# Final residual add: the first three chunks now go through a DRAM copy of x and an accumulating store, the other five keep the vector add

A Trainium2 kernel in raw Bass, reviewed for correctness before it was run.

## The reference

~~~python
import numpy as np
import jax
import jax.numpy as jnp
def _softmax(x, axis=-1):
    return jax.nn.softmax(x, axis=axis)
def _gelu(x):
    return jax.nn.gelu(x, approximate=True)
def _silu(x):
    return jax.nn.silu(x)
def _sigmoid(x):
    return jax.nn.sigmoid(x)
def _layernorm(x, axis=-1, eps=1e-05):
    m = jnp.mean(x, axis=axis, keepdims=True)
    v = jnp.var(x, axis=axis, keepdims=True)
    return (x - m) / jnp.sqrt(v + eps)
def _scatter_add(tgt, idx, src, axis=0):
    return tgt.at[idx].add(src)
def _segment_sum(src, seg, n):
    return jax.ops.segment_sum(src, seg, n)
kernel_name = 'mk_recurrent_d1_jaxref_r8_073b31'
def setup_inputs(seed: int=0):
    np.random.seed(seed)
    _w = jnp.asarray
    def _L0_attn_setup():
        import jax, jax.numpy as jnp
        import numpy as np
        D_MODEL = 256
        NHEAD = 16
        LN_EPS = 1e-05
        key = jax.random.key(seed)
        ks = jax.random.split(key, 6)
        scale = 1.0 / np.sqrt(D_MODEL)
        return {'x': jax.random.normal(ks[0], (4, 512, D_MODEL), dtype=jnp.float32), 'Wq': jax.random.normal(ks[1], (D_MODEL, D_MODEL), dtype=jnp.float32) * scale, 'Wv': jax.random.normal(ks[2], (D_MODEL, D_MODEL), dtype=jnp.float32) * scale, 'Wg': jax.random.normal(ks[3], (D_MODEL, D_MODEL), dtype=jnp.float32) * scale, 'Wo': jax.random.normal(ks[4], (D_MODEL, D_MODEL), dtype=jnp.float32) * scale, 'beta': jnp.full((NHEAD,), -0.2, dtype=jnp.float32), 'ln_g': jnp.ones((D_MODEL,), dtype=jnp.float32), 'ln_b': jnp.zeros((D_MODEL,), dtype=jnp.float32)}
    _L0_attn_in = _L0_attn_setup()
    def _L0_ffn_setup():
        import jax, jax.numpy as jnp
        import numpy as np
        NUM_EXPERTS = 8
        TOP_K = 2
        key = jax.random.key(seed)
        ks = jax.random.split(key, 5)
        B, L, D, H = (2, 256, 256, 512)
        return {'layer_input': jax.random.normal(ks[0], (B, L, D), jnp.float32), 'router_weight': jax.random.normal(ks[1], (NUM_EXPERTS, D), jnp.float32) * 0.02, 'w_in': jax.random.normal(ks[2], (NUM_EXPERTS, 2 * H, D), jnp.float32) * 0.02, 'w_out': jax.random.normal(ks[3], (NUM_EXPERTS, D, H), jnp.float32) * 0.02, 'bias': jax.random.normal(ks[4], (D,), jnp.float32) * 0.02}
    _L0_ffn_in = _L0_ffn_setup()
    _d = {'L0_attn_x': _L0_attn_in['x'], 'L0_attn_Wq': _L0_attn_in['Wq'], 'L0_attn_Wv': _L0_attn_in['Wv'], 'L0_attn_Wg': _L0_attn_in['Wg'], 'L0_attn_Wo': _L0_attn_in['Wo'], 'L0_attn_beta': _L0_attn_in['beta'], 'L0_attn_ln_g': _L0_attn_in['ln_g'], 'L0_attn_ln_b': _L0_attn_in['ln_b'], 'L0_ffn_router_weight': _L0_ffn_in['router_weight'], 'L0_ffn_w_in': _L0_ffn_in['w_in'], 'L0_ffn_w_out': _L0_ffn_in['w_out'], 'L0_ffn_bias': _L0_ffn_in['bias']}
    _x0 = _d['L0_attn_x']
    _d['L0_attn_x'] = jax.random.normal(jax.random.fold_in(jax.random.key(seed), 1), (8, 512, 256), dtype=_x0.dtype)
    del _x0
    return _d
def reference(L0_attn_x, L0_attn_Wq, L0_attn_Wv, L0_attn_Wg, L0_attn_Wo, L0_attn_beta, L0_attn_ln_g, L0_attn_ln_b, L0_ffn_router_weight, L0_ffn_w_in, L0_ffn_w_out, L0_ffn_bias):
    def _L0_attn_ref(x, Wq, Wv, Wg, Wo, beta, ln_g, ln_b):
        import jax, jax.numpy as jnp
        import numpy as np
        D_MODEL = 256
        NHEAD = 16
        LN_EPS = 1e-05
        B, S, D = x.shape
        H = NHEAD
        Dh = D // H
        q = (x @ Wq).reshape(B, S, H, Dh)
        v = (x @ Wv).reshape(B, S, H, Dh)
        lam = jax.nn.sigmoid(beta)[None, :, None]
        v_t = jnp.moveaxis(v, 1, 0)
        def step(prev, vt):
            new = lam * prev + vt
            return (new, new)
        _, rest = jax.lax.scan(step, v_t[0], v_t[1:])
        states = jnp.concatenate([v_t[:1], rest], axis=0)
        states = jnp.moveaxis(states, 0, 1)
        y = (q * states).reshape(B, S, D)
        mu = jnp.mean(y, axis=-1, keepdims=True)
        var = jnp.var(y, axis=-1, keepdims=True)
        y = (y - mu) * jax.lax.rsqrt(var + LN_EPS) * ln_g + ln_b
        gate = jax.nn.silu(x @ Wg)
        y = y * gate
        return y @ Wo
    def _L0_ffn_ref(layer_input, router_weight, w_in, w_out, bias):
        import jax, jax.numpy as jnp
        import numpy as np
        NUM_EXPERTS = 8
        TOP_K = 2
        B, L, D = layer_input.shape
        x = layer_input.reshape(-1, D)
        T = x.shape[0]
        logits = (x @ router_weight.T).astype(jnp.float32)
        top_vals, top_idx = jax.lax.top_k(logits, TOP_K)
        top_gates = jax.nn.softmax(top_vals, axis=1).astype(x.dtype)
        dense_gates = jnp.zeros((T, NUM_EXPERTS), x.dtype)
        dense_gates = dense_gates.at[jnp.arange(T)[:, None], top_idx].set(top_gates)
        def expert_step(acc, ew):
            wi, wo, g = ew
            h = x @ wi.T
            a, b = jnp.split(h, 2, axis=-1)
            o = jax.nn.silu(a) * b @ wo.T
            return (acc + g[:, None] * o, None)
        acc, _ = jax.lax.scan(expert_step, jnp.zeros_like(x), (w_in, w_out, dense_gates.T))
        return acc.reshape(B, L, D) + bias
    x = L0_attn_x
    xn = _layernorm(x, axis=-1)
    s = _L0_attn_ref(xn, L0_attn_Wq, L0_attn_Wv, L0_attn_Wg, L0_attn_Wo, L0_attn_beta, L0_attn_ln_g, L0_attn_ln_b)
    g = _silu(_L0_ffn_ref(xn, L0_ffn_router_weight, L0_ffn_w_in, L0_ffn_w_out, L0_ffn_bias))
    x = x + s * g
    return x
_drawn_inputs = setup_inputs
def setup_inputs(seed=0):
    import zlib
    import numpy as np
    out = dict(_drawn_inputs(seed))
    spreads = {'L0_attn_beta': (-0.20000000298023224, 0.6),
     'L0_attn_ln_g': (1.0, 0.6),
     'L0_attn_ln_b': (0.0, 0.8)}
    factors = {'L0_attn_Wq': 6.976,
     'L0_attn_Wv': 6.883,
     'L0_attn_Wg': 7.312,
     'L0_attn_Wo': 6.877,
     'L0_ffn_router_weight': 8.0,
     'L0_ffn_w_in': 8.0,
     'L0_ffn_w_out': 8.0,
     'L0_ffn_bias': 37.82}
    for name, (base, spread) in spreads.items():
        noise = np.random.default_rng([zlib.crc32(name.encode()), seed]).standard_normal(out[name].shape)
        drawn = base * np.exp(spread * noise) if base else spread * noise
        out[name] = jnp.asarray(drawn.astype(out[name].dtype))
    for name, factor in factors.items():
        out[name] = (out[name] * factor).astype(out[name].dtype)
    return out
~~~

## The kernel before

This version passed the check below.

Parts that the change does not touch are left out, as marked.

~~~python
from contextlib import ExitStack
import numpy as np
import concourse.bass as bass
from concourse import mybir
F32, F16, I32 = mybir.dt.float32, mybir.dt.float16, mybir.dt.int32
ALU, ACT, AX = mybir.AluOpType, mybir.ActivationFunctionType, mybir.AxisListType
P = 128
B, S, D = 8, 512, 256
T = B * S
NT = T // P
KD = D // P
TPC = S // P
CH = B
NH = 16
E, HID, TOPK = 8, 512, 2
KH = HID // P
BLOCK = 256
SB = BLOCK // P
PAIRS = TOPK * T // BLOCK
SINGLES = E - 1
BLOCKS = PAIRS + SINGLES
UNIT_ROWS = P
LIST = PAIRS + E
REGION = T + BLOCK
SLOTS = E * REGION + BLOCK
META = 4
ROW = D + META
EW = KD * 2 * HID + KH * D
W_CHUNKS = CH - 2
PIECES = 4
PIECE = E * EW // (W_CHUNKS * PIECES)
STAGES = 4
X_EARLY = 7
AHEAD = 4
GROUPS = 2
GT = NT // GROUPS
GC = CH // GROUPS
WSCALE = 16.0
EPS = 1e-5
MASKED = -3.0e38
ROWS_OUT = T + P
N_SCATTERS = TOPK * NT
SCATTERS_FIRST = 14
SCATTERS_EACH = 8
def repeat(eng, peeled, end, stride, body):
    for i in range(0, peeled, stride):
        body(i)
    with eng.Fori(peeled, end - stride + 1, stride) as i:
        body(i)
def units(b):
    return SB if not isinstance(b, int) or b < PAIRS else 1
def scatters_before(b, i):
    if not isinstance(b, int):
        return b if i == 0 else b - 1
    return sum(units(a) for a in range(i, b, 2))
def scatters_other(b, i):
    if not isinstance(b, int):
        return b if i == 0 else b + 1
    return sum(units(a) for a in range(1 - i, b, 2))
def build(nc, x, wq, wv, wg, wo, beta, ln_g, ln_b, router, w_exp, bias, out):
    ctx = ExitStack()
    with ctx:
        def sb(name, shape, dt=F32):
            return ctx.enter_context(nc.sbuf_tensor(name, shape, dt))
        def sem(name):
            return ctx.enter_context(nc.semaphore(name))
        slots_dram = nc.dram_tensor("slots_dram", (SLOTS, ROW), F32).ap()
        y_dram = nc.dram_tensor("y_dram", (ROWS_OUT, D), F32).ap()
        w_raw = sb("w_raw", [P, E * EW])
        w_hi = w_raw[:, 0:E * EW // 2].bitcast(F16)
        w_lo = w_raw[:, E * EW // 2:E * EW].bitcast(F16)
        xst = w_raw[:, E * EW - NT * D:E * EW].rearrange("p (t d) -> p t d", d=D)
        rows_raw = sb("rows_raw", [P, NT * ROW])
        rows = rows_raw[:, :].rearrange("p (t r) -> p t r", r=ROW)
        xs_raw = sb("xs_raw", [P, NT * D])
        xnT = xs_raw[:, :].bitcast(F16).rearrange("p (c q n) -> p c q n", c=CH, q=2 * KD)
        s_all = xs_raw[:, :].rearrange("p (t d) -> p t d", d=D)
        WORK = 5 * KD * S + STAGES * PIECE
        work = sb("work", [P, WORK])
        at = [0]
        def part(raw, words):
            at[0] += words
            return raw[:, at[0] - words:at[0]]
        def recurrence_buffers(raw):
            n = KD * S
            return (part(raw, n).rearrange("p (m n) -> p m n", m=KD),
                    part(raw, n).rearrange("p (m n) -> p m n", m=KD),
                    part(raw, n // 2).bitcast(F16).rearrange("p (m n) -> p m n", m=KD),
                    part(raw, n // 2).bitcast(F16).rearrange("p (m n) -> p m n", m=KD))
        z = part(work, KD * S).rearrange("p (j d) -> p j d", d=D)
        gate = part(work, KD * S).rearrange("p (m n) -> p m n", m=KD)
        x_early = work[:, at[0]:WORK].rearrange("p (t d) -> p t d", d=D)
        early_buffers = recurrence_buffers(work)
# ... lines 94 to 115 left out
        at[0] = 0
        res = [part(w_raw, TPC * D).rearrange("p (t d) -> p t d", t=TPC) for _ in range(CH)]
        x_late = part(w_raw, (CH - X_EARLY) * TPC * D).rearrange("p (t d) -> p t d", d=D)
        assert at[0] <= E * EW
# ... lines 120 to 160 left out
        stat = [sb(f"stat{i}", [P, 3, TPC]) for i in range(AHEAD)]
        pad_row = sb("pad_row", [1, E], I32)
        blk_e = sb("blk_e", [P, BLOCKS])
        blk_off = sb("blk_off", [1, BLOCKS], I32)
        blk_row = sb("blk_row", [1, BLOCKS], I32)
        pos_i = [sb(f"pos_i{c}", [P, NT], I32) for c in range(TOPK)]
        bankA, bankB, bankC, bankD = [
            ctx.enter_context(nc.psum_tensor(f"bank{n}", [P, 2, 512], F32)) for n in "ABCD"]
        AB = [bankA, bankB]
        logits_ps = bankD[:, 0, 0:NT * E].rearrange("p (t e) -> p t e", t=NT)
        rank_ps = bankD[:, 1, 0:E * NT].rearrange("p (g e t) -> p g e t", g=GROUPS, e=E)
        total_ps = bankD[:, 1, E * NT:2 * E * NT].rearrange("p (g e t) -> p g e t", g=GROUPS, e=E)
        slots_ps = [bankD[:, i, :].rearrange("p (k n) -> p k n", k=KD) for i in range(2)]
        def gt_ps(i):
            return AB[i][:, 0, :].rearrange("p (m n) -> p m n", m=KH)
        def flat(a):
            return a.rearrange("p m n -> p (m n)")
        first_slots_ps = [bankB[:, i, :].rearrange("p (k n) -> p k n", k=KD) for i in range(2)]
        def slots_ps_of(b, i):
            return first_slots_ps[i] if isinstance(b, int) and b < 2 else slots_ps[i]
        x_loaded = [sem(f"x_loaded{i}") for i in range(2)]
        rt_loaded, wat_loaded, cols_loaded, y_started = map(
            sem, ("rt_loaded", "wat_loaded", "cols_loaded", "y_started"))
        wst_loaded = [sem(f"wst_loaded{i}") for i in range(STAGES)]
        consts, pool_step = sem("consts"), sem("pool_step")
        rt_hi, rt_split = sem("rt_hi"), sem("rt_split")
        lam_th, lam_ready = sem("lam_th"), sem("lam_ready")
        wat_hi_ready, wat_lo_ready = sem("wat_hi_ready"), sem("wat_lo_ready")
        bn_done, x_var, x_rstd, x_norm = map(sem, ("bn_done", "x_var", "x_rstd", "x_norm"))
        xt_ps, xt_hi_ready, xt_lo_ready = map(sem, ("xt_ps", "xt_hi_ready", "xt_lo_ready"))
        logits_done, route_step, chosen_ready, ranks_done = map(
            sem, ("logits_done", "route_step", "chosen_ready", "ranks_done"))
        tops_ready, th_ready, routed = map(sem, ("tops_ready", "th_ready", "routed"))
        blocks_ready, rows_scattered, pads_filled = map(
            sem, ("blocks_ready", "rows_scattered", "pads_filled"))
        v_ps, q_ps, g_ps, yt_ps, zt_ps, o_ps = map(
            sem, ("v_ps", "q_ps", "g_ps", "yt_ps", "zt_ps", "o_ps"))
        states_ready, prod_ready, ybn_done, y_var, y_rstd, z_ready = map(
            sem, ("states_ready", "prod_ready", "ybn_done", "y_var", "y_rstd", "z_ready"))
        w_ready, gate_ready, p_ready, p_hi_ready, p_lo_ready, s_ready = map(
            sem, ("w_ready", "gate_ready", "p_ready", "p_hi_ready", "p_lo_ready", "s_ready"))
        w_hi_ready, w_lo_ready = sem("w_hi_ready"), sem("w_lo_ready")
        x_early_loaded, x_late_loaded = sem("x_early_loaded"), sem("x_late_loaded")
        slot_loaded = [sem(f"slot_loaded{i}") for i in range(2)]
        slot_t_ps, slot_hi_ready, slot_lo_ready, h_ps, y_ps, y_sb = map(
            sem, ("slot_t_ps", "slot_hi_ready", "slot_lo_ready", "h_ps", "y_ps", "y_sb"))
        sil_ready, g_ready, g_hi_ready, g_split = map(
            sem, ("sil_ready", "g_ready", "g_hi_ready", "g_split"))
        one_h_ps, one_sil, one_g, one_gt_ps, one_g_hi, one_split = map(
            sem, ("one_h_ps", "one_sil", "one_g", "one_gt_ps", "one_g_hi", "one_split"))
        meta_ready, one_meta_loaded, one_meta_ready, dest_ready = map(
            sem, ("meta_ready", "one_meta_loaded", "one_meta_ready", "dest_ready"))
        y_scattered = [sem(f"y_scattered{i}") for i in range(2)]
        y_loaded = [sem(f"y_loaded{c}") for c in range(CH)]
        moe_silu, gated, dve_added = map(sem, ("moe_silu", "gated", "dve_added"))
        stored = sem("stored")
        x_v = x.rearrange("(t p) d -> p t d", p=P)
        out_v = out.rearrange("(t p) d -> p t d", p=P)
        y_v = y_dram.rearrange("(t p) d -> p t d", p=P)
        slots_v = slots_dram.rearrange("(n p) r -> p n r", p=P)
        w_exp_v = w_exp.rearrange("p (n w) -> p n w", w=PIECE)
        block = ctx.enter_context(nc.Block())
        @block.sync
        def _(sp):
            def load_x(g):
                for i in range(2):
                    if not isinstance(g, int) or g >= 2:
                        sp.wait_ge(x_loaded[i], g * 8)
                    sp.dma_start(xst[:, bass.ds(g * TPC + i * TPC, TPC), :],
                                 x_v[:, bass.ds(g * TPC + i * TPC, TPC), :]).then_inc(x_loaded[i], 16)
            repeat(sp, 2, CH, 2, load_x)
            def load_w(c):
                for i in range(PIECES):
                    if not isinstance(c, int) or c * PIECES + i >= STAGES:
                        sp.wait_ge(w_lo_ready, c * PIECES + (i + 1 - STAGES))
                    sp.dma_start(wst[:, i % STAGES, :], w_exp_v[:, bass.ds(c * PIECES + i, 1), :].rearrange(
                        "p a w -> p (a w)")).then_inc(wst_loaded[i % STAGES], 16)
            for c in range(3):
                load_w(c)
            sp.wait_ge(blocks_ready, 1)
            no_tokens = fill32[:, :].unsqueeze(1).to_broadcast([P, SB, ROW])
            sp.dma_start(slots_v[:, E * REGION // P:, :], no_tokens).then_inc(pads_filled, 16)
            for e in range(E):
                row = sp.value_load(pad_row[0:1, e:e + 1], min_val=0, max_val=SLOTS - BLOCK)
                sp.dma_start(slots_dram[bass.ds(row, BLOCK), :].rearrange("(s p) r -> p s r", p=P),
                             no_tokens).then_inc(pads_filled, 16)
            with sp.Fori(3, W_CHUNKS) as c:
                load_w(c)
            for t in range(0, NT, 2 * TPC):
                sp.dma_start(y_v[:, t:t + 2 * TPC, :], bias.unsqueeze(1).to_broadcast([P, 2 * TPC, D]))\
                  .then_inc(y_started, 16)
            sp.dma_start(y_v[:, NT, :], bias).then_inc(y_started, 16)
            sp.wait_ge(pads_filled, 16 * (E + 1))
            sp.wait_ge(rows_scattered, 16 * N_SCATTERS)
            def load_slots(b, i):
                if not isinstance(b, int) or b >= 2:
                    sp.wait_ge(slot_t_ps, b - 1)
                if not isinstance(b, int) or 2 <= b < PAIRS + 2:
                    sp.wait_ge(meta_ready, b - 1)
                row = sp.value_load(blk_row[0:1, bass.ds(b, 1)], min_val=0, max_val=E * REGION // P)
                sp.dma_start(slot_in[i][:, 0:units(b), :], slots_v[:, bass.ds(row, units(b)), :])\
                  .then_inc(slot_loaded[i], 16)
            def two(b):
                load_slots(b, 0)
                load_slots(b + 1, 1)
                for c in range(b - 2, min(b, X_EARLY)) if isinstance(b, int) and b >= 2 else ():
                    if c == 0:
                        sp.wait_ge(w_lo_ready, W_CHUNKS * PIECES)
                        sp.wait_ge(o_ps, CH)
                    tiles = slice(c * TPC, (c + 1) * TPC)
                    sp.dma_start(x_early[:, tiles, :], x_v[:, tiles, :]).then_inc(x_early_loaded, 16)
                if isinstance(b, int) and b == X_EARLY + 1:
                    for n in range(SINGLES):
                        row = sp.value_load(blk_row[0:1, PAIRS + n:PAIRS + n + 1], min_val=0,
                                            max_val=E * REGION // P)
                        sp.dma_start(one_in[:, n:n + 1, :], slots_v[:, bass.ds(row, 1), D:ROW])\
                          .then_inc(one_meta_loaded, 16)
            repeat(sp, X_EARLY + 3, PAIRS, 2, two)
            for b in range(PAIRS, BLOCKS):
                load_slots(b, b % 2)
            sp.wait_ge(y_ps, BLOCKS)
            sp.dma_start(x_late, x_v[:, X_EARLY * TPC:, :]).then_inc(x_late_loaded, 16)
            for i in range(2):
                sp.wait_ge(y_scattered[i], 16 * scatters_before(BLOCKS, i))
            for c in range(CH):
                sp.dma_start(res[c], y_v[:, c * TPC:(c + 1) * TPC, :]).then_inc(y_loaded[c], 16)
            for c in range(CH):
                sp.wait_ge(dve_added, c + 1)
                sp.dma_start(out_v[:, c * TPC:(c + 1) * TPC, :], res[c]).then_inc(stored, 16)
            sp.wait_ge(stored, 16 * CH)
        @block.gpsimd
        def _(pool):
            n = [0]
            def step(ins):
                n[0] += 1
                ins.then_inc(pool_step, 1)
                pool.wait_ge(pool_step, n[0])
            step(pool.memset(fill32[:, :], 0.0))
            step(pool.iota(fill32[:, D + META - 1:D + META], [[1, 1]], base=T, channel_multiplier=1,
                           allow_small_or_imprecise_dtypes=True))
            pool.nop().then_inc(consts, 1)
            pool.memset(neg_half[:, :], -0.5)
            pool.memset(spare[:, :], 0.0)
            pool.memset(ident32[:, :], 0.0)
            pool.memset(not_before[:, :], -1.0)
            step(pool.memset(ones16[:, :], 1.0))
            pool.affine_select(out=ident32[:, :], in_=ident32[:, :], compare_op=ALU.not_equal, fill=1.0,
                               base=0, pattern=[[-1, P]], channel_multiplier=1)
            step(pool.affine_select(out=not_before[:, :], in_=not_before[:, :], compare_op=ALU.is_ge, fill=0.0,
                                    base=0, pattern=[[-1, P]], channel_multiplier=1))
            pool.nop().then_inc(consts, 1)
            def rstd(i, var_ready, count, out_ready):
                pool.wait_ge(var_ready, count)
                pool.tensor_scalar(stat[i][:, 2, :], mv[i][:, :, 0], -1.0, None, ALU.mult)
                step(pool.tensor_scalar(stat[i][:, 0, :], mv[i][:, :, 1], EPS, None, ALU.add))
                step(pool.tensor_tensor(stat[i][:, 1, :], stat[i][:, 0, :], neg_half[:, :], ALU.pow))
                pool.tensor_tensor(stat[i][:, 2, :], stat[i][:, 2, :], stat[i][:, 1, :],
                                   ALU.mult).then_inc(out_ready, 1)
            for g in range(AHEAD - 1):
                rstd(g, x_var, g + 1, x_rstd)
            pool.iota(e_of[:, :, :], [[0, NT], [1, E]], base=0, channel_multiplier=0,
                      allow_small_or_imprecise_dtypes=True)
            pool.iota(tok_row[:, :], [[P, NT]], base=0, channel_multiplier=1,
                      allow_small_or_imprecise_dtypes=True)
            for a, pairs, odds in ((pair_of, (0, [[1, PAIRS]]), (PAIRS, [[1, E // 2], [0, 2]])),
                                   (odd_of, (SINGLES, [[1, PAIRS]]), (0, [[1, E]])),
                                   (unit_of, (0, [[SB, PAIRS]]), (SB * PAIRS, [[1, E]]))):
                for part_of, (first, pattern) in ((a[:, 0:PAIRS], pairs), (a[:, PAIRS:LIST], odds)):
                    pool.iota(part_of, pattern, base=first, channel_multiplier=0,
                              allow_small_or_imprecise_dtypes=True)
            step(pool.memset(n_pair[:, E:E + 1], 0.0))
            pool.iota(region[:, :], [[REGION, E]], base=0, channel_multiplier=0,
                      allow_small_or_imprecise_dtypes=True)
            step(pool.memset(seg[:, :, :], 1.0))
            step(pool.memset(seg[:, :, 0:1], 0.0))
            pool.nop().then_inc(consts, 1)
            for g in range(AHEAD - 1, CH):
                if g >= AHEAD:
                    pool.wait_ge(x_norm, g + 1 - AHEAD)
                rstd(g % AHEAD, x_var, g + 1, x_rstd)
            scatters = [(pos_i[k][:, t:t + 1], rows[:, t, :]) for t in range(NT) for k in range(TOPK)]
            def scatter(first, end):
                for a in range(first, end):
                    slot, row = scatters[a]
                    if a % (TOPK * GT) == 0:
# ... lines 346 to 372 left out
                pool.tensor_tensor(gate_c[i][:, :], slot_in[i][:, :, D + 1], is_first[i][:, :], ALU.mult)\
                    .then_inc(pool_step, 1)
                pool.wait_ge(pool_step, b * 3 + n_meta + 3)
                pool.tensor_tensor(gate_c[i][:, :], gate_c[i][:, :], slot_in[i][:, :, D + 2], ALU.add)
                pool.tensor_copy(dest_f[i][:, :], slot_in[i][:, :, D + 3]).then_inc(meta_ready, 1)
            def meta_ones():
                pool.wait_ge(one_meta_loaded, 16 * SINGLES)
                before = n_meta + 3 * PAIRS
                pool.tensor_tensor(one_first, one_in[:, :, 0], blk_e[:, PAIRS:BLOCKS], ALU.subtract)\
                    .then_inc(pool_step, 1)
                pool.wait_ge(pool_step, before + 1)
                pool.tensor_scalar(one_first, one_first, 0.0, None, ALU.is_equal).then_inc(pool_step, 1)
                pool.wait_ge(pool_step, before + 2)
                pool.tensor_tensor(one_gate, one_in[:, :, 1], one_first, ALU.mult).then_inc(pool_step, 1)
                pool.wait_ge(pool_step, before + 3)
                pool.tensor_tensor(one_gate, one_gate, one_in[:, :, 2], ALU.add)
                pool.tensor_copy(one_dest, one_in[:, :, 3]).then_inc(one_meta_ready, 1)
            def scatter_y(b, i, first=False):
                ones = isinstance(b, int) and b >= PAIRS
                pool.wait_ge(y_sb, b + 1)
                if first:
                    pool.wait_ge(y_started, 16 * (NT // (2 * TPC) + 1))
                else:
                    pool.wait_ge(y_scattered[1 - i], 16 * scatters_other(b, i))
                if ones:
                    behind = one_spare[:, b - PAIRS:b - PAIRS + 1]
                    pool.tensor_tensor(behind, spare[:, 6:7], spare[:, 6:7], ALU.add)
                else:
                    pool.wait_ge(meta_ready, b + 1)
                    if not isinstance(b, int) or b >= 2:
                        pool.wait_ge(y_scattered[i], 16 * scatters_before(b, i))
                    pool.tensor_tensor(spare[:, 2 + i:3 + i], spare[:, 6:7], spare[:, 6:7], ALU.add)
                    pool.tensor_copy(dest[i][:, :], dest_f[i][:, :]).then_inc(dest_ready, 1)
                    pool.wait_ge(dest_ready, b + 1)
                    pool.tensor_tensor(behind_cast[:, i:i + 1], spare[:, 6:7], spare[:, 6:7], ALU.add)
                for s in range(units(b)):
                    to = one_dest[:, b - PAIRS:b - PAIRS + 1] if ones else dest[i][:, s:s + 1]
                    pool.indirect_dma_start(
                        out=y_dram, out_offset=bass.IndirectOffsetOnAxis(to, 0),
                        in_=ys[i][:, s, :], in_offset=None, bounds_check=ROWS_OUT - 1,
                        oob_is_err=True, compute_op=ALU.add).then_inc(y_scattered[i], 16)
            pool.wait_ge(rows_scattered, 16 * N_SCATTERS)
            meta(0, 0, True)
            meta(1, 1, True)
            scatter_y(0, 0, True)
            with pool.Fori(2, PAIRS - 1, 2) as b:
                meta(b, 0, False)
                scatter_y(b - 1, 1)
                meta(b + 1, 1, False)
                scatter_y(b, 0)
            meta_ones()
            scatter_y(PAIRS - 1, 1)
            pool.wait_ge(one_meta_ready, 1)
            for b in range(PAIRS, BLOCKS):
                scatter_y(b, b % 2)
        @block.scalar
        def _(act):
            act.dma_start(rt_st[:, :, :], router).then_inc(rt_loaded, 16)
            for n, a in enumerate((wq, wv, wg, wo)):
                act.dma_start(wat_st[:, n, :, :], a.rearrange("(k p) d -> p k d", p=P))\
                   .then_inc(wat_loaded, 16)
            for n, a in enumerate((beta, ln_g, ln_b)):
                act.dma_start(cols[:, n, :], a).then_inc(cols_loaded, 16)
            act.wait_ge(consts, 2)
            act.activation(spare[:, 3:4], spare[:, 2:3], ACT.Silu)
            act.wait_ge(rt_loaded, 16)
            act.activation(rt[:, :, 0, :], rt_st[:, :, :], ACT.Copy, scale=WSCALE).then_inc(rt_hi, 1)
            def norm_x(g):
                i = g % AHEAD
                act.wait_ge(x_rstd, g + 1)
                for j in range(g * TPC, (g + 1) * TPC):
                    last = act.activation(rows[:, j, 0:D], xst[:, j, :], ACT.Identity,
                                          bias=stat[i][:, 2, j % TPC:j % TPC + 1],
                                          scale=stat[i][:, 1, j % TPC:j % TPC + 1])
                last.then_inc(x_norm, 1)
            def high_xt(g, i):
                act.wait_ge(xt_ps, g + 1)
                act.activation(xnT[:, g, 0:KD, :], AB[i][:, :, :], ACT.Copy).then_inc(xt_hi_ready, 1)
            def route_gates(g):
                tiles = slice(g * GT, (g + 1) * GT)
                act.wait_ge(tops_ready, g + 1)
                act.activation(th[:, tiles], th[:, tiles], ACT.Tanh, scale=0.5 / WSCALE).then_inc(th_ready, 1)
            norm_x(0)
            act.wait_ge(cols_loaded, 48)
            act.activation(cols[:, 3, :], cols[:, 0, :], ACT.Tanh, scale=0.5).then_inc(lam_th, 1)
            for g in range(1, CH):
                norm_x(g)
                high_xt(g - 1, 1 - g % 2)
                if g == GC + 1:
                    act.wait_ge(wat_loaded, 64)
                    act.activation(wat_hi[:, :, :, :], wat_st, ACT.Copy, scale=WSCALE)\
                       .then_inc(wat_hi_ready, 1)
                if g == GC + 2:
                    route_gates(0)
            high_xt(CH - 1, 1)
            route_gates(1)
            def affine(c, buffers=early_buffers):
                _, w, _, _ = buffers
                act.wait_ge(zt_ps, c)
                if not isinstance(c, int) or c >= 2:
                    act.wait_ge(p_lo_ready, KD * (c - 1))
                for m in range(KD):
                    act.activation(w[:, m, :], bankD[:, m, :], ACT.Identity, bias=cols[:, 2, m:m + 1],
                                   scale=cols[:, 1, m:m + 1]).then_inc(w_ready, 1)
            def split_p(c, buffers=early_buffers):
                _, w, p_hi, _ = buffers
                if not isinstance(c, int) or c >= 2:
                    act.wait_ge(o_ps, c - 1)
                for m in range(KD):
                    act.wait_ge(p_ready, KD * (c - 1) + m + 1)
                    act.activation(p_hi[:, m, :], w[:, m, :], ACT.Copy).then_inc(p_hi_ready, 1)
# ... lines 484 to 572 left out
            for c in range(CH):
                act.wait_ge(y_loaded[c], 16)
                act.activation(res[c], res[c], ACT.Silu).then_inc(moe_silu, 1)
        @block.vector
        def _(dve):
# ... lines 578 to 610 left out
            def choose(g):
                tiles = slice(g * GT, (g + 1) * GT)
                def by_token(a):
                    return a[:, tiles].unsqueeze(2).to_broadcast([P, GT, E])
                lg_g, lg2_g = logits_ps[:, tiles, :], lg2[:, tiles, :]
                cand_g, e_g = cand[:, tiles, :], e_of[:, tiles, :]
                dve.wait_ge(logits_done, (g + 1) * GC)
                dve.wait_ge(consts, 3)
                for c, src in enumerate((lg_g, lg2_g)):
                    step(dve.tensor_reduce(top[c][:, tiles], src, AX.X, ALU.max))
                    step(dve.tensor_tensor(cand_g, src, by_token(top[c]), ALU.is_equal))
                    step(dve.scalar_tensor_tensor(cand_g, cand_g, -16.0, e_g, ALU.mult, ALU.add))
                    step(dve.tensor_reduce(least[c][:, tiles], cand_g, AX.X, ALU.min))
                    step(dve.tensor_tensor(oh[c][:, tiles, :], cand_g, by_token(least[c]), ALU.is_equal))
                    if c == 0:
                        step(dve.scalar_tensor_tensor(lg2_g, oh[0][:, tiles, :], MASKED, lg_g,
                                                      ALU.mult, ALU.add))
                dve.tensor_tensor(chosen[:, g, :, :].rearrange("p e t -> p t e"), oh[0][:, tiles, :],
                                  oh[1][:, tiles, :], ALU.add).then_inc(chosen_ready, 1)
                dve.tensor_tensor(th[:, tiles], top[0][:, tiles], top[1][:, tiles], ALU.subtract)\
                   .then_inc(tops_ready, 1)
            def count(g):
# ... lines 633 to 638 left out
            def place(g):
                tiles = slice(g * GT, (g + 1) * GT)
                slot_g, cand_g = slot_of[:, g, :, :], cand[:, tiles, :]
                start = region if g == 0 else base
                step(dve.tensor_tensor(slot_g, slot_g, start[:, :].unsqueeze(2).to_broadcast([P, E, GT]),
                                       ALU.add))
                for c in range(TOPK):
                    step(dve.tensor_tensor(cand_g, oh[c][:, tiles, :], slot_g.rearrange("p e t -> p t e"),
                                           ALU.mult))
                    step(dve.tensor_reduce(pos[c][:, tiles], cand_g, AX.X, ALU.add))
                    dve.tensor_copy(pos_i[c][:, tiles], pos[c][:, tiles])
                dve.tensor_copy(rows[:, tiles, D], least[0][:, tiles])
                dve.tensor_copy(rows[:, tiles, D + 3], tok_row[:, tiles])
                dve.wait_ge(th_ready, g + 1)
                dve.tensor_scalar(rows[:, tiles, D + 1], th[:, tiles], 1.0 / WSCALE, None, ALU.mult)
                dve.tensor_scalar(rows[:, tiles, D + 2], th[:, tiles], -0.5 / WSCALE, 0.5 / WSCALE,
                                  ALU.mult, ALU.add).then_inc(routed, 1)
                if g == 0:
# ... lines 657 to 811 left out
                    dve.wait_ge(meta_ready, b + 1)
                if not first:
                    dve.wait_ge(y_scattered[i], 16 * scatters_before(b, i))
                gates = one_gate[:, b - PAIRS:b - PAIRS + 1] if ones else gate_c[i]
                for s in range(units(b)):
                    last = dve.tensor_scalar(ys[i][:, s, :], bankC[:, i, s * D:s * D + D],
                                             gates[:, s:s + 1], None, ALU.mult)
                last.then_inc(y_sb, 1)
            def halves(b, i, last=False):
                half(b, i, 0)
                if not last:
                    low_slots(b + 1, 1 - i)
                half(b, i, 1)
            low_slots(0, 0)
            low_slots(1, 1)
            half(0, 0, 0)
            times_gate(CH)
            half(0, 0, 1)
            low_p(CH)
            halves(1, 1)
            gate_y(0, 0, True)
            with dve.Fori(2, PAIRS - 3, 2) as b:
                halves(b, 0)
                gate_y(b - 1, 1, False)
                halves(b + 1, 1)
                gate_y(b, 0, False)
            for b in range(PAIRS - 2, PAIRS):
                halves(b, b % 2)
                gate_y(b - 1, (b - 1) % 2, False)
            for n in range(SINGLES):
                b, i = PAIRS + n, (PAIRS + n) % 2
                dve.wait_ge(one_sil, n + 1)
                if n >= 2:
                    dve.wait_ge(one_gt_ps, n - 1)
                dve.scalar_tensor_tensor(flat(g32[i]), flat(sil[i]), 1.0 / WSCALE, AB[i][:, 1, :],
                                         ALU.mult, ALU.mult).then_inc(one_g, 1)
                if n < SINGLES - 1:
                    low_slots(b + 1, 1 - i)
                gate_y(b - 1, 1 - i, False)
                dve.wait_ge(one_g_hi, n + 1)
                dve.tensor_tensor(g_lo[i][:, :, 0:P], gt_ps(i), g_hi[i][:, :, 0:P], ALU.subtract)\
                   .then_inc(one_split, 1)
            gate_y(BLOCKS - 1, (BLOCKS - 1) % 2, False)
            def finish(c):
                dve.wait_ge(moe_silu, c + 1)
                dve.wait_ge(s_ready, CH)
                dve.tensor_tensor(res[c], res[c], s_all[:, c * TPC:(c + 1) * TPC, :], ALU.mult)\
                   .then_inc(gated, 1)
            def add_x(c):
                dve.wait_ge(gated, c + 1)
                dve.wait_ge(x_early_loaded, 16 * X_EARLY)
                dve.wait_ge(x_late_loaded, 16)
                dve.tensor_tensor(res[c], res[c], x_of(c), ALU.add).then_inc(dve_added, 1)
            for c in range(CH):
                finish(c)
                if c >= 1:
                    add_x(c - 1)
            add_x(CH - 1)
        @block.tensor
        def _(pe):
            def three(out_ap, pairs, hi_l, lo_l, hi_r, lo_r):
                todo = [(a(k), b(k)) for k in pairs for a, b in ((hi_l, hi_r), (hi_l, lo_r), (lo_l, hi_r))]
                for n, (lhsT, rhs) in enumerate(todo):
                    last = pe.matmul(out_ap, lhsT, rhs, start=(n == 0), stop=(n == len(todo) - 1))
                return last
            pe.wait_ge(consts, 2)
            def transpose_x(g, i):
                pe.wait_ge(x_norm, g + 1)
                if g >= 2:
                    pe.wait_ge(xt_lo_ready, g - 1)
                for j in range(TPC):
                    for k in range(KD):
                        last = pe.transpose(AB[i][:, k, j * P:j * P + P],
                                            rows[:, g * TPC + j, k * P:k * P + P], ident32[:, :])
                last.then_inc(xt_ps, 1)
            def route_x(g):
                pe.wait_ge(xt_lo_ready, g + 1)
                for j in range(TPC):
                    for q in range(2 * KD):
                        for h in range(2):
                            last = pe.matmul(logits_ps[:, g * TPC + j, :], xnT[:, g, q, j * P:j * P + P],
                                             rt[:, q % KD, h, :], start=(q == 0 and h == 0),
                                             stop=(q == 2 * KD - 1 and h == 1))
                return last
            def count_ranks(g):
                pe.wait_ge(chosen_ready, g + 1)
                chosen_g = chosen[:, g, :, :].rearrange("p e t -> p (e t)")
                pe.matmul(rank_ps[:, g, :, :].rearrange("p e t -> p (e t)"), not_before[:, :], chosen_g,
                          start=True, stop=True)
                pe.matmul(total_ps[:, g, :, :].rearrange("p e t -> p (e t)"), ones16[:, :], chosen_g,
                          start=True, stop=True).then_inc(ranks_done, 1)
            def project_half(bank, a, c, m):
                return three(bank[:, m, :], range(KD),
                             lambda k: wat_hi[:, a, k, m * P:m * P + P],
                             lambda k: wat_lo[:, a, k, m * P:m * P + P],
                             lambda k: xnT[:, bass.ds(c, 1), k, :].rearrange("p a n -> p (a n)"),
                             lambda k: xnT[:, bass.ds(c, 1), KD + k, :].rearrange("p a n -> p (a n)"))
            def project(bank, a, c):
                project_half(bank, a, c, 0)
                return project_half(bank, a, c, 1)
            transpose_x(0, 0)
            pe.wait_ge(rt_split, 1)
            for g in range(1, CH - 1):
                transpose_x(g, g % 2)
                if g == GC + 1:
                    count_ranks(0)
                if g < CH - 2:
                    route_x(g - 1).then_inc(logits_done, 1)
            pe.wait_ge(wat_lo_ready, 1)
            project_half(bankC, 2, 0, 0)
            transpose_x(CH - 1, 1)
# ... lines 923 to 1072 left out
_OUT_SHAPE = (B, S, D)
def kernel(L0_attn_x, L0_attn_Wq, L0_attn_Wv, L0_attn_Wg, L0_attn_Wo, L0_attn_beta, L0_attn_ln_g,
# ... lines 1075 to 1096 left out
    args = [nc.dram_tensor(k, v.shape, mybir.dt.from_np(v.dtype), kind="ExternalInput").ap()
            for k, v in arrays.items()]
    out = nc.dram_tensor("out", (T, D), F32, kind="ExternalOutput").ap()
# ... lines 1100 to 1103 left out
~~~

## The change

The tail of the kernel is a serial chain of load, SiLU, multiply, add x and store for each chunk. This version takes the add of x off VectorE for the first `ADDING = 3` chunks. SP copies those rows of x straight into `out` early, and GpSimd then adds the gated product onto them with an accumulating DMA. Chunks 3 to 7 keep the vector add and the plain store, so the two paths share the tail work.

~~~diff
--- before.py
+++ after.py
@@ -34,8 +34,9 @@
 AHEAD = 4
 GROUPS = 2
 GT = NT // GROUPS
 GC = CH // GROUPS
+ADDING = 3
 WSCALE = 16.0
 EPS = 1e-5
 MASKED = -3.0e38
 ROWS_OUT = T + P
@@ -212,9 +213,9 @@
             sem, ("meta_ready", "one_meta_loaded", "one_meta_ready", "dest_ready"))
         y_scattered = [sem(f"y_scattered{i}") for i in range(2)]
         y_loaded = [sem(f"y_loaded{c}") for c in range(CH)]
         moe_silu, gated, dve_added = map(sem, ("moe_silu", "gated", "dve_added"))
-        stored = sem("stored")
+        stored, added, x_placed = sem("stored"), sem("added"), sem("x_placed")
         x_v = x.rearrange("(t p) d -> p t d", p=P)
         out_v = out.rearrange("(t p) d -> p t d", p=P)
         y_v = y_dram.rearrange("(t p) d -> p t d", p=P)
         slots_v = slots_dram.rearrange("(n p) r -> p n r", p=P)
@@ -277,18 +278,22 @@
                           .then_inc(one_meta_loaded, 16)
             repeat(sp, X_EARLY + 3, PAIRS, 2, two)
             for b in range(PAIRS, BLOCKS):
                 load_slots(b, b % 2)
+            for c in range(ADDING):
+                tiles = slice(c * TPC, (c + 1) * TPC)
+                sp.dma_start(out_v[:, tiles, :], x_v[:, tiles, :]).then_inc(x_placed, 16)
             sp.wait_ge(y_ps, BLOCKS)
             sp.dma_start(x_late, x_v[:, X_EARLY * TPC:, :]).then_inc(x_late_loaded, 16)
             for i in range(2):
                 sp.wait_ge(y_scattered[i], 16 * scatters_before(BLOCKS, i))
             for c in range(CH):
                 sp.dma_start(res[c], y_v[:, c * TPC:(c + 1) * TPC, :]).then_inc(y_loaded[c], 16)
-            for c in range(CH):
-                sp.wait_ge(dve_added, c + 1)
+            for c in range(ADDING, CH):
+                sp.wait_ge(dve_added, c - ADDING + 1)
                 sp.dma_start(out_v[:, c * TPC:(c + 1) * TPC, :], res[c]).then_inc(stored, 16)
-            sp.wait_ge(stored, 16 * CH)
+            sp.wait_ge(stored, 16 * (CH - ADDING))
+            sp.wait_ge(added, 16 * ADDING)
         @block.gpsimd
         def _(pool):
             n = [0]
             def step(ins):
@@ -424,8 +429,13 @@
             scatter_y(PAIRS - 1, 1)
             pool.wait_ge(one_meta_ready, 1)
             for b in range(PAIRS, BLOCKS):
                 scatter_y(b, b % 2)
+            pool.wait_ge(x_placed, 16 * ADDING)
+            for c in range(ADDING):
+                pool.wait_ge(gated, c + 1)
+                pool.dma_start(out_v[:, c * TPC:(c + 1) * TPC, :], res[c], accum_op=ALU.add)\
+                    .then_inc(added, 16)
         @block.scalar
         def _(act):
             act.dma_start(rt_st[:, :, :], router).then_inc(rt_loaded, 16)
             for n, a in enumerate((wq, wv, wg, wo)):
@@ -863,9 +873,9 @@
                 dve.wait_ge(x_late_loaded, 16)
                 dve.tensor_tensor(res[c], res[c], x_of(c), ALU.add).then_inc(dve_added, 1)
             for c in range(CH):
                 finish(c)
-                if c >= 1:
+                if c >= ADDING + 1:
                     add_x(c - 1)
             add_x(CH - 1)
         @block.tensor
         def _(pe):
~~~

## The check

The check is the build for the chip, then a run in the instruction-level simulator with its race detector on. The run must end, and the outputs must be finite and agree with the reference within bounds. The ways it can end:

A. it passes
B. a data race: two accesses to the same memory (SBUF, PSUM or DRAM) that nothing orders, a PSUM bank conflict among them
C. a semaphore race: a wait that different increments can meet, or an increment or clear that is not ordered with a wait and can change what the wait sees
D. deadlock or hang: instructions wait on each other for ever, whether the build finds the cycle, the simulator stops, or the run times out
E. NaN or inf turns up in an output or on the way
F. wrong values: finite, but they differ from the reference by more than the check allows
G. a read of memory that was never written or still holds another tile's data, or an access out of bounds
H. the build refuses the kernel: no space, an operand or instruction that the hardware rules do not allow, or a check of the builder such as low-precision accumulation
I. the chip stops the program with an error

## The review, before the run

**Order of copy and accumulate on `out` (highest risk).** The accumulate reads `out` and writes it back, so the copy must have landed first. The Trainium skill, "DMA: Bandwidth & Descriptors", says that only the full completion count orders two DMAs.
- SP issues three copies, each with `.then_inc(x_placed, 16)`, for a total of 48.
- GpSimd waits `x_placed, 16 * ADDING` = 48 before its first accumulate. That is the whole total, so partial counts of different copies cannot satisfy it.
- The copies fill every element of those rows, so the accumulate meets no unwritten output.

**Overlap inside `out`.** With `"(t p) d -> p t d"`, chunk c covers rows 512c to 512c+511. Copies and accumulates touch chunks 0 to 2, and SP stores touch `range(ADDING, CH)`, 3 to 7. The three accumulates are disjoint from each other and name each element once.

**`res[c]` as the source of the accumulate.**
- The writers are the SP load of `y_v`, the ScalarE SiLU and the VectorE multiply in `finish`. They are chained by `y_loaded[c]`, `moe_silu` and `gated`.
- GpSimd waits `gated, c + 1`. `gated` is incremented only by `finish`, in chunk order on one engine, so count c+1 means chunk c is done.
- For a later write, `add_x` runs at trips c = 4 to 7 with argument 3 to 6, then once with 7. It never touches `res[0..2]`, so no vector write meets the DMA read.

**Counts.**
- `dve_added` gets five increments (chunks 3 to 7). SP waits `c - ADDING + 1` = 1 to 5, matching chunk for chunk.
- `stored` gets 5 × 16 = 80, and the wait is `16 * (CH - ADDING)` = 80.
- `added` gets 48, and SP waits 48 before the end, so no accumulate is left in flight.
- `gated` still gets eight increments; the GpSimd waits are additional readers and change no count.

**Deadlock.**
- GpSimd waits for `x_placed` after all its scatters. SP issues the copies after the last `load_slots` and before its `y_ps` and `y_scattered` waits.
- `load_slots` needs `slot_t_ps` and, up to block PAIRS+1, `meta_ready`. GpSimd gives the latter in its loop, before its new waits.
- `gated` needs `moe_silu`, then `y_loaded`, then SP past `y_scattered`. Those scatters are already issued when GpSimd reaches the new code. There is no cycle.

**Waits that moved.** The first `add_x` is now `add_x(3)`, and it still waits for `x_early_loaded` at 16·7 and `x_late_loaded` at 16. `finish` reads only `res[c]` and `s_all`, with `s_ready, CH` waited, so it did not depend on the earlier `add_x`. Chunks 0 to 2 of `x_early` are still loaded and now unused, which is only waste. `res` and `x_late` overlay weights; both loads still follow `sp.wait_ge(y_ps, BLOCKS)`.

**Operand rules.**
- Accumulation during a DMA belongs to the GpSimd path by the same skill page, and `pool.dma_start` is that path. There is no cast: both sides are F32.
- Each accumulate is [128, 4, 256] with 1 KiB DRAM runs, 512 runs in all. At 16 engines that is 32 runs per engine, a modest count. The copy has the same shape on both sides.
- Two more semaphores bring the visible total to about 95, under the 256 on the core, of which some are reserved.

**Numerics.** The result is `x + s*silu(y)` with one fp32 addition, as before.

**Least trusted place.** `pool.dma_start(..., accum_op=ALU.add)` is the only plain accumulating DMA visible; the existing scatters use `indirect_dma_start(..., compute_op=ALU.add)`. The keyword and the lowering of the direct form are not proved by the shown code. The semantics are the same read, add and write that the scatters into `y_dram` already rely on.

Chances: A 88%, B 3%, C 1%, D 1%, E 1%, F 2%, G 1%, H 3%, I 0%.

Forecast: A

## The result

The version passed the check.

## An earlier try

An earlier version of this change failed with a semaphore race:

~~~text
SemaphoreRace: SP (I-732) increments semaphore 192:stored from 48 to 64 and is not ordered after Pool (I-6191)'s wait for it >= 48, which can be met by Pool (I-1295) (incremented it to 16), Pool (I-1297) (incremented it to 32), Pool (I-1299) (incremented it to 48) and also by Pool (I-1297) (incremented it to 32), Pool (I-1299) (incremented it to 48) and this update: on hardware the wait may pass after either.
~~~

From that version to this one:

~~~diff
--- before.py
+++ after.py
@@ -208,19 +208,19 @@
         sil_ready, g_ready, g_hi_ready, g_split = map(
             sem, ("sil_ready", "g_ready", "g_hi_ready", "g_split"))
         one_h_ps, one_sil, one_g, one_gt_ps, one_g_hi, one_split = map(
             sem, ("one_h_ps", "one_sil", "one_g", "one_gt_ps", "one_g_hi", "one_split"))
         meta_ready, one_meta_loaded, one_meta_ready, dest_ready = map(
             sem, ("meta_ready", "one_meta_loaded", "one_meta_ready", "dest_ready"))
         y_scattered = [sem(f"y_scattered{i}") for i in range(2)]
         y_loaded = [sem(f"y_loaded{c}") for c in range(CH)]
         moe_silu, gated, dve_added = map(sem, ("moe_silu", "gated", "dve_added"))
-        stored, x_placed = sem("stored"), sem("x_placed")
+        stored, added, x_placed = sem("stored"), sem("added"), sem("x_placed")
         x_v = x.rearrange("(t p) d -> p t d", p=P)
         out_v = out.rearrange("(t p) d -> p t d", p=P)
         y_v = y_dram.rearrange("(t p) d -> p t d", p=P)
         slots_v = slots_dram.rearrange("(n p) r -> p n r", p=P)
         w_exp_v = w_exp.rearrange("p (n w) -> p n w", w=PIECE)
         block = ctx.enter_context(nc.Block())
         @block.sync
         def _(sp):
             def load_x(g):
@@ -285,19 +285,20 @@
             sp.wait_ge(y_ps, BLOCKS)
             sp.dma_start(x_late, x_v[:, X_EARLY * TPC:, :]).then_inc(x_late_loaded, 16)
             for i in range(2):
                 sp.wait_ge(y_scattered[i], 16 * scatters_before(BLOCKS, i))
             for c in range(CH):
                 sp.dma_start(res[c], y_v[:, c * TPC:(c + 1) * TPC, :]).then_inc(y_loaded[c], 16)
             for c in range(ADDING, CH):
                 sp.wait_ge(dve_added, c - ADDING + 1)
                 sp.dma_start(out_v[:, c * TPC:(c + 1) * TPC, :], res[c]).then_inc(stored, 16)
-            sp.wait_ge(stored, 16 * CH)
+            sp.wait_ge(stored, 16 * (CH - ADDING))
+            sp.wait_ge(added, 16 * ADDING)
         @block.gpsimd
         def _(pool):
             n = [0]
             def step(ins):
                 n[0] += 1
                 ins.then_inc(pool_step, 1)
                 pool.wait_ge(pool_step, n[0])
             step(pool.memset(fill32[:, :], 0.0))
             step(pool.iota(fill32[:, D + META - 1:D + META], [[1, 1]], base=T, channel_multiplier=1,
@@ -427,19 +428,19 @@
             meta_ones()
             scatter_y(PAIRS - 1, 1)
             pool.wait_ge(one_meta_ready, 1)
             for b in range(PAIRS, BLOCKS):
                 scatter_y(b, b % 2)
             pool.wait_ge(x_placed, 16 * ADDING)
             for c in range(ADDING):
                 pool.wait_ge(gated, c + 1)
                 pool.dma_start(out_v[:, c * TPC:(c + 1) * TPC, :], res[c], accum_op=ALU.add)\
-                    .then_inc(stored, 16)
+                    .then_inc(added, 16)
         @block.scalar
         def _(act):
             act.dma_start(rt_st[:, :, :], router).then_inc(rt_loaded, 16)
             for n, a in enumerate((wq, wv, wg, wo)):
                 act.dma_start(wat_st[:, n, :, :], a.rearrange("(k p) d -> p k d", p=P))\
                    .then_inc(wat_loaded, 16)
             for n, a in enumerate((beta, ln_g, ln_b)):
                 act.dma_start(cols[:, n, :], a).then_inc(cols_loaded, 16)
             act.wait_ge(consts, 2)
~~~

## Which parts matter

Each of these was run through the same check:

- the change without its part at lines 287 to 290 (from `for c in range(CH):`) of the kernel before: failed with a data race ("RaceCondition: Single-core race (core 0) / WRITE(out) without proper synchronization with prior op WRITE(out) that updates added to 16, but this WRITE only waited on added >= 0. Both are SDMA packets (numbered per (queue, engine) ring, over the whole run, in the order their producers registered them): prior is packets on SWDGE queue 0 (qPoolDynamic) engines 0,1,2,3,4,5,6,7,8,9,10,11,12,13,14,15 (#135 on engine 0); current is packets on HWDGE queue of SP (qSPDynamicHW) engines 0,1,2,3,4,5,6,7,8,9,10,11,12,13,14,15 (#111 on engine 0): different DMA queues,")
- the change without its part at lines 428 to 428 (from `@block.scalar`) of the kernel before: deadlocked ("DeadlockException: Deadlock detected! / simulate(): machine quiescent with 5 timeline(s) still parked — deadlock: /   core 0 I-6172: parked on SemWait { wait: SyncWait { sync_type: semaphore, id: 193, ant_name: Some("added"), wait_mode: sem_ge_imm, wait_value: Some(48), wait_reg: None }, receive_overhead_ns: 0 }")

## Why

The change splits the writers of `out` into three groups: SP copies of x, GpSimd accumulates, and SP stores. It holds because the stores keep to other rows than the copies and the accumulates, each group counts on its own semaphore, and the accumulates wait for the copies.

**Copy, then accumulate, on chunks 0 to 2.** An accumulate reads its destination and writes it later, so the copy must have landed. SP's three copies give `x_placed` 3 × 16 = 48. GpSimd waits `pool.wait_ge(x_placed, 16 * ADDING)`, the whole total. A wait of 16 or 32 could pass on shares of several copies while one was unfinished. That slip was not run.

**Accumulates against stores.** `for c in range(ADDING, CH)` keeps SP's stores on chunks 3 to 7. One run left out this part, which restores SP stores of all eight chunks. It failed with a race between a WRITE of `out` from the GpSimd queue, the one that updates `added` to 16, and a WRITE of `out` from the SP queue that "only waited on added >= 0". Counting shows that this variant could not have ended either: its store loop would wait for `dve_added` up to 8, against five increments. The race was reported first.

**A separate semaphore for the accumulates.** The earlier try counted the accumulates and the stores on `stored`. Its totals balanced: 3 × 16 + 5 × 16 = 128 = `16 * CH`. It still failed with a semaphore race. A GpSimd wait for `stored` at 48 could be met by the three GpSimd DMAs, or by two of them plus SP's increment. Such a wait cannot show that all three accumulates are done.

With `added`, only GpSimd DMAs increment the one and only SP DMAs the other. SP waits 80 on `stored` and 48 on `added`. No GpSimd line shown waits on `stored`, so the origin of the wait in the message is not settled.

**The end of the program.** SP's last line is `sp.wait_ge(added, 16 * ADDING)`. The accumulates that raise `added` stand at the end of the GpSimd block. The run without them deadlocked, with a wait for `added` at 48 parked. The only printed wait of that form is this SP line, so SP waited for increments that no instruction made. The message says five timelines were parked but shows one.

In the full version GpSimd reaches the accumulates after its last scatter. Their waits on `gated` rest on SP loads that wait for `y_ps` and for the scatters, and GpSimd has issued all its scatters by then, so the new waits close no cycle.

**The source `res[c]`.** `pool.wait_ge(gated, c + 1)` follows the multiply of chunk c. `if c >= ADDING + 1:` calls `add_x` with 3 to 6 in the loop and with 7 after it, five increments in all. SP's `c - ADDING + 1` runs from 1 to 5, so each store meets its own chunk.

Had `if c >= 1:` stayed, `add_x(0)` would have written `res[0]` with nothing to hold it back from the accumulate's read. `dve_added` at 1 would then have meant chunk 0, and SP could have stored chunk 3 before its add. This was not run.

**Numbers.** x is copied exactly, and one fp32 add brings in the product.

**Not settled.** The `x_placed` copies, their wait and the VectorE condition were not left out one at a time. No run measured whether the change saves time.

## On a chip

The order of copy and accumulate rests on the full completion count, which the Trainium skill page "DMA: Bandwidth & Descriptors" gives as the only ordering a kernel author has between DMAs, and the code waits for it. Whether this direct accumulating DMA into `out` gives the same values on a chip, and whether it shortens the tail, was not tried in any run shown.

## The review in hindsight

The forecast was right. The deciding step was tracing all three writers of `out` and closing copy against accumulate with "That is the whole total, so partial counts of different copies cannot satisfy it." The two neighbouring steps, chunk ranges and counts, match the runs with a part left out: without the narrowed stores there is a race on `out`, and without the accumulates a wait for `added` at 48 never ends.

The step "Counts" was right for this version, but it checked `stored` and `added` by their totals and did not say that each is raised by one engine. The earlier try shows that balanced totals are not enough: increments adding up to 128 matched the printed wait of 128, and it still raced, over a wait at 48 that no printed line makes. Asking which sets of increments can meet the printed wait would not have found this, since 128 was the whole total. Two engines raising `stored` was the sign visible in the code.

The least trusted place, the plain `accum_op` DMA, built and ran.

## What to carry to other kernels

When DMAs from two engines finish the same job, balanced totals are not proof. Check which engines raise each completion semaphore, and give each issuing engine its own; the wait that raced here was not in the printed code. For each wait, also list every set of increments that can meet it, since several DMAs of one engine in flight on one semaphore can fill each other's counts too.

When part of an output moves to a read-add-write path, take those rows out of the old store loop, and rebase the old path's waits and final totals. Order the accumulate after the full count of whatever wrote its base, and make the end of the program wait for the accumulates too.
